# A change to a kernel

A Trainium2 kernel in Tile. Each change is traced through the code before it is run; then its result is given, and at the end why.

## The inputs

From the reference program:

~~~python
kernel_name = 'mk_gnn_preln_d1_gnn_r8_07dfc9'
def setup_inputs(seed: int=0):
    np.random.seed(seed)
    _w = jnp.asarray
    def _rec_inputs():
        import jax
        import jax.numpy as jnp
        _gk = jax.random.key(seed)
        x = -8.776e-05 + 1 * jax.random.normal(jax.random.fold_in(_gk, 1), (2500, 256), jnp.float32)
        src = jax.random.randint(jax.random.fold_in(_gk, 2), (80000,), 0, 2500, jnp.int32)
        dst = jax.random.randint(jax.random.fold_in(_gk, 3), (80000,), 0, 2500, jnp.int32)
        _o = jnp.argsort(dst, stable=True)
        src = src[_o]
        dst = dst[_o]
        return (x, src, dst)
    x, src, dst = _rec_inputs()
    def _L0_gnn_setup():
        import jax, jax.numpy as jnp
        import numpy as np
        N = 2500
        E = 40000
        DIN = 256
        DOUT = 256
        L = 3
        def _edge_conv(x, src, dst, W, b):
            xi = x[dst]
            xj = x[src]
            m = jnp.concatenate([xi, xj - xi], axis=-1) @ W + b
            s = jax.ops.segment_sum(m, dst, num_segments=N)
            cnt = jax.ops.segment_sum(jnp.ones((dst.shape[0],), m.dtype), dst, num_segments=N)
            return s / jnp.maximum(cnt, 1.0)[:, None]
        key = jax.random.key(seed)
        ks = jax.random.split(key, 4 + 2 * L)
        x = jax.random.normal(ks[0], (N, DIN), dtype=jnp.float32)
        edge_index = jax.random.randint(ks[1], (2, E), 0, N, dtype=jnp.int64)
        scale = 0.05
        inp = {'x': x, 'edge_index': edge_index}
        din = DIN
        for l in range(L):
            inp[f'W{l}'] = jax.random.normal(ks[2 + l], (2 * din, DOUT), dtype=jnp.float32) * scale
            inp[f'b{l}'] = jnp.zeros((DOUT,), dtype=jnp.float32)
            din = DOUT
        cat_dim = DIN + L * DOUT
        inp['Wf'] = jax.random.normal(ks[2 + L], (cat_dim, DOUT), dtype=jnp.float32) * scale
        inp['bf'] = jnp.zeros((DOUT,), dtype=jnp.float32)
        return inp
    _L0_gnn_all = _L0_gnn_setup()
    _L0_gnn_in = {k: v for k, v in _L0_gnn_all.items() if k in ('W0', 'b0', 'W1', 'b1', 'W2', 'b2', 'Wf', 'bf')}
    del _L0_gnn_all
    return {'x': x, 'src': src, 'dst': dst, 'L0_gnn_W0': _L0_gnn_in['W0'], 'L0_gnn_b0': _L0_gnn_in['b0'], 'L0_gnn_W1': _L0_gnn_in['W1'], 'L0_gnn_b1': _L0_gnn_in['b1'], 'L0_gnn_W2': _L0_gnn_in['W2'], 'L0_gnn_b2': _L0_gnn_in['b2'], 'L0_gnn_Wf': _L0_gnn_in['Wf'], 'L0_gnn_bf': _L0_gnn_in['bf']}
~~~

## The kernel

This version passes the check below. Parts that the changes do not touch are left out, as marked.

~~~python
from contextlib import ExitStack
import concourse.bass as bass
import concourse.tile as tile
from concourse import mybir
from concourse.masks import make_identity
from concourse._compat import with_exitstack
F32 = mybir.dt.float32
I32 = mybir.dt.int32
AF = mybir.ActivationFunctionType
OP = mybir.AluOpType
PSUM = bass.MemoryType.PSUM
DRAM = bass.MemoryType.DRAM
@with_exitstack
def general(ctx: ExitStack, tc: tile.TileContext, x, src, dst, Ws, bs, Wf, bf, out):
    nc = tc.nc
    P = 128
    N, D = x.shape
    E = src.shape[0]
    NT = (N + P - 1) // P
    NP = NT * P
    LAST = N - (NT - 1) * P
    L = len(Ws)
    DC = D // P
    NCH = E // P
    J = 5
    NB = NCH // J
    EB = J * P
    G = 512
    NG = NP // G
    TG = G // P
    KL = 5
    CELLS = NP * NP
# ... lines 33 to 35 left out
    const = ctx.enter_context(tc.tile_pool(name="const", bufs=1))
    dram = ctx.enter_context(tc.tile_pool(name="dram", bufs=1, space=DRAM))
    ps_big = ctx.enter_context(tc.tile_pool(name="ps_big", bufs=2, space=PSUM))
# ... lines 39 to 41 left out
    at = dram.tile([CELLS + EB, 1], F32, name="at")
# ... lines 43 to 56 left out
    ident = const.tile([P, P], F32, name="ident")
    make_identity(nc, ident)
    ones = const.tile([P, 1], F32, name="ones")
    nc.vector.memset(ones, 1.0)
    acc = const.tile([P, NT, D], F32, name="acc")
# ... lines 62 to 67 left out
    def row_of(v, name):
        t = const.tile([P, D], F32, name=name)
        nc.scalar.dma_start(t, bass.AP(tensor=v.tensor, offset=v.offset, ap=[[0, P], [1, D]]))
        return t
    wf_sb = const.tile([P, (L + 1) * DC, D], F32, name="wf_sb")
    nc.scalar.dma_start(wf_sb, Wf.rearrange("(c p) d -> p c d", p=P))
    bf_sb = row_of(bf, "bf_sb")
    w_sb, b_sb = [], []
    for l in range(L):
        w = const.tile([P, 2 * DC, D], F32, name=f"w{l}")
        nc.scalar.dma_start(w, Ws[l].rearrange("(c p) d -> p c d", p=P))
        w_sb.append(w)
        b_sb.append(row_of(bs[l], f"b{l}"))
# ... lines 81 to 87 left out
    for j in range(J):
        nc.vector.tensor_scalar(weight[:, j, :], order, float(j * P), BIG, op0=OP.is_lt, op1=OP.mult)
        nc.vector.tensor_scalar(weight[:, j, :], weight[:, j, :], 1.0, None, op0=OP.add)
    key = bpool.tile([P, NCH], F32, name="key")
    nc.vector.scalar_tensor_tensor(key, src_i, float(NP), dst_i, op0=OP.mult, op1=OP.add)
    past = bpool.tile([P, NB, J], F32, name="past")
# ... lines 94 to 102 left out
    def count_block(b):
# ... lines 104 to 108 left out
        for j in range(J):
            c = b * J + j
            junk = bwork.tile([P, EB], F32, name="junk", bufs=1)
            nc.vector.scalar_tensor_tensor(junk, row[:, :EB], key[:, c:c + 1], weight[:, j, :],
                                           op0=OP.is_equal, op1=OP.mult, accum_out=found[:, j:j + 1])
        cell = bwork.tile([P, J], F32, name="cell")
        nc.vector.scalar_tensor_tensor(cell, found, BIG, past[:, b, :], op0=OP.is_lt, op1=OP.mult)
# ... lines 116 to 118 left out
        for j in range(J):
            d = nc.gpsimd.indirect_dma_start(
                out=at[:, :], out_offset=bass.IndirectOffsetOnAxis(ap=cell_i[:, j:j + 1], axis=0),
                in_=found[:, j:j + 1], in_offset=None, compute_op=OP.add)
            for o in adds:
                tc.declare_no_dep(d.ins, o.ins, reason="distinct cells within a block")
            behind(d)
            adds.append(d)
        latest[:] = adds
    h = [const.tile([P, NT, D], F32, name=f"h{i}") for i in range(2)]
    hT = const.tile([P, DC, NP], F32, name="hT")
    def take(l, t):
# ... lines 131 to 134 left out
        nc.scalar.copy(hT[:, :, t * P:(t + 1) * P], pt)
        pf = ps_one.tile([P, D], F32, name="pf")
        for c in range(DC):
            nc.tensor.matmul(pf, hT[:, c, t * P:(t + 1) * P], wf_sb[:, l * DC + c, :],
                             start=(c == 0), stop=(c == DC - 1))
        nc.vector.tensor_add(acc[:, t, :], acc[:, t, :], pf)
        if l == L:
            n = P if t < NT - 1 else LAST
            nc.scalar.dma_start(out[t * P:t * P + n, :], acc[:n, t, :])
    def normalize(t):
# ... lines 145 to 149 left out
        nc.vector.tensor_scalar(rs, mv[:, 1:2], 1e-5, None, op0=OP.add)
# ... lines 151 to 153 left out
        nc.vector.tensor_scalar(n, acc[:, t, :], mv[:, 0:1], rs, op0=OP.subtract, op1=OP.mult)
        nc.scalar.activation(h[0][:, t, :], n, AF.Relu)
        nc.vector.tensor_add(acc[:, t, :], acc[:, t, :], bf_sb)
    wd = [const.tile([P, DC, D], F32, name=f"wd{l}") for l in range(L)]
    for b in range(NB):
        count_block(b)
        if b == 0:
            for l in range(L):
# ... lines 162 to 166 left out
    counts = at[0:CELLS, :].rearrange("(k p n) o -> p k (n o)", p=P, n=NP)
    stream = ctx.enter_context(tc.tile_pool(name="stream", bufs=4))
    some = const.tile([P, NT], F32, name="some")
    share = const.tile([P, NT], F32, name="share")
    def group(l, g):
        hl, hn = h[l % 2], h[(l + 1) % 2]
        pa = ps_big.tile([P, 2, G], F32, name="big")
        if l == 0:
            total = work.tile([P, G], F32, name="total")
        for q in range(0, NT, KL):
            a = stream.tile([P, KL, G], F32, name="a")
            behind(nc.sync.dma_start(a, counts[:, q:q + KL, g * G:(g + 1) * G]))
            for k in range(q, q + KL):
                for c in range(DC):
                    nc.tensor.matmul(pa[:, c, :], hl[:, k, c * P:(c + 1) * P], a[:, k - q, :],
# ... lines 182 to 188 left out
        nc.vector.tensor_copy(agg[:, 0, :], pa[:, 0, :])
        nc.scalar.copy(agg[:, 1, :], pa[:, 1, :])
# ... lines 191 to 198 left out
        for s in range(TG):
            t = g * TG + s
            pm = ps_mix.tile([P, 2, D], F32, name="pm")
            for c in range(DC):
                nc.tensor.matmul(pm[:, 0, :], hT[:, c, t * P:(t + 1) * P], wd[l][:, c, :],
# ... lines 204 to 209 left out
            nc.vector.scalar_tensor_tensor(m, pm[:, 1, :], share[:, t:t + 1], m, op0=OP.mult, op1=OP.add)
            nc.scalar.activation(hn[:, t, :], m, AF.Relu, scale=some[:, t:t + 1])
            take(l + 1, t)
    for l in range(L):
# ... lines 214 to 217 left out
class InOrder:
    def __init__(self, tc, engine):
        self.tc, self.engine = tc, engine
# ... lines 221 to 226 left out
def run(it):
    for _ in it:
        pass
def weave(one, n_one, two, n_two):
    i = j = 0
    while one is not None or two is not None:
# ... lines 233 to 240 left out
def chain(*its):
    for it in its:
        yield from it
@with_exitstack
def by_windows(ctx: ExitStack, tc: tile.TileContext, x, src, dst, Ws, bs, Wf, bf, out, missing):
    nc = tc.nc
    PE, DVE, ACT, POOL, SP = nc.tensor, nc.vector, nc.scalar, nc.gpsimd, nc.sync
    PEo, DVEo, POOLo, ACTo, SPo = (InOrder(tc, e) for e in (PE, DVE, POOL, ACT, SP))
    P = 128
    N, D = x.shape
    E = src.shape[0]
    NT = (N + P - 1) // P
    NP = NT * P
    LAST = N - (NT - 1) * P
    L = len(Ws)
    DC = D // P
    R = E // P
    W = 6
    CH = 2
    S = 8
    CAP = CH * P
    SKIP = 2
    NW = -(-N // W)
    NV = NW * W
    WG = (NW + P - 1) // P
    IN_LAST = NW - (WG - 1) * P
# ... lines 267 to 273 stand in the diff
    while sum(GWS) < NW:
        GWS.append(min(84, NW - sum(GWS)))
    G = max(GWS) * W
    GS = G
    NG = len(GWS)
    Q = NT // 2
    BY_TURNS = [k for b in range(0, NT, 5) for i in (0, 1) for k in range(b + i, b + 5, 2)]
    assert NT == 2 * Q
    PAD = 96
    assert W <= S - 2 and NT * S <= 256
    MORE = 4 - R % 4
    HR = (R + MORE) // 2
    assert NP <= 4096 and HR <= 512
    assert E == P * R and N <= NV <= NP and BW * NB <= 512 and G <= 512 and CAP <= 256
    assert E + P < 2 ** 24 and LAST <= PAD < P - 1 and D == DC * P
    const = ctx.enter_context(tc.tile_pool(name="const", bufs=1))
    dram = ctx.enter_context(tc.tile_pool(name="wdram", bufs=1, space=DRAM))
    wpool = ctx.enter_context(tc.tile_pool(name="wpool", bufs=2))
    first_layer = ctx.enter_context(ExitStack())
    early = first_layer.enter_context(tc.tile_pool(name="early", bufs=1))
    hot = first_layer.enter_context(tc.tile_pool(name="hot", bufs=2))
    head = [ctx.enter_context(ExitStack()) for _ in range(2)]
    ps_z = head[0].enter_context(tc.tile_pool(name="ps_z", bufs=4, space=PSUM, side="right"))
    ps_t = head[1].enter_context(tc.tile_pool(name="ps_t", bufs=2, space=PSUM))
    ps = [head[1].enter_context(tc.tile_pool(name="ps_c", bufs=2, space=PSUM))]
    def bank():
        return ps[-1].tile([P, 512], F32, name="bank")
    acc = const.tile([P, NT, D], F32, name="acc")
    hT = const.tile([P, DC, NP], F32, name="hT")
    zh = const.tile([P, 2, Q * D + 32], F32R, name="zh")
    zl = const.tile([P, 2, Q * D + 32], F32R, name="zl")
    key_m = early.tile([P, NW, CH, REP], BF16, name="key_m")
    key_n = early.tile([P, NW, CH, REP], BF16, name="key_n")
    away = early.tile([P, WG, CAP], BF16, name="away")
# ... lines 308 to 314 stand in the diff
    iota_m = const.tile([P, P], BF16, name="iota_m")
    iota_n = const.tile([P, NB], BF16, name="iota_n")
    deg = const.tile([P, WG, W], F32, name="deg")
    gsum = const.tile([P, WG, W + 2], F32, name="gsum")
    nc_ = const.tile([P, W + 2], F32, name="nc_")
    deg_b = const.tile([P, WG, W], BF16, name="deg_b")
    lim = const.tile([P, WG], F32, name="lim")
    below = const.tile([P, WG], F32, name="below")
    const.tile([P, 16], F32, name="between")
    pairs = [(0, 1), (2, 3)]
    alone = NG - 1
    assert NG == 5
    a_dram = [dram.tile([P, NT, GS], BF16, name=f"a_dram{g}") for g in range(NG)]
    apools = [first_layer.enter_context(tc.tile_pool(name="apool0", bufs=1))]
    pre = ctx.enter_context(ExitStack())
    pp = pre.enter_context(tc.tile_pool(name="pre", bufs=1))
    pw = pre.enter_context(tc.tile_pool(name="prework", bufs=2))
    shift = pp.tile([P, P + 1], F32, name="shift")
# ... lines 333 to 338 left out
    dst_i = pp.tile([P, R], I32, name="dst_i")
    ACTo.dma_start(dst_i, dst_rows)
    DVE.memset(acc[:, NT - 1, :], 0.0)
    xr = x[0:(NT - 1) * P, :].rearrange("(k p) d -> p k d", p=P)
    def load_x(queue, a, b):
        queue.dma_start(acc[:, a:min(b, NT - 1), :], xr[:, a:min(b, NT - 1), :])
        if b == NT:
            queue.dma_start(acc[:LAST, NT - 1, :], x[(NT - 1) * P:N, :])
    chunks = [(0, 2), (2, 6), (6, 12), (12, NT)]
    load_x(SPo, *chunks[0])
    load_x(SPo, *chunks[1])
    load_x(ACTo, *chunks[2])
# ... lines 351 to 365 stand in the diff
    load_x(SPo, *chunks[3])
    load_wf(0, SPo)
    load_wt(0, SPo)
    lim_i = pp.tile([P, WG], I32, name="lim_i")
    POOLo.iota(lim_i[:, :WG - 1], pattern=[[P * W, WG - 1]], base=0, channel_multiplier=W)
    POOLo.iota(lim_i[:, WG - 1:], pattern=[[0, 1]], base=NP, channel_multiplier=0)
    POOLo.iota(lim_i[:IN_LAST, WG - 1:], pattern=[[0, 1]], base=(WG - 1) * P * W, channel_multiplier=W)
    limr_i = pp.tile([P, WG * P], I32, name="limr_i")
    POOLo.iota(limr_i[:, :NW], pattern=[[W, NW]], base=0, channel_multiplier=0)
    POOLo.iota(limr_i[:, NW:], pattern=[[0, WG * P - NW]], base=NP, channel_multiplier=0)
    row_i = pp.tile([P, MORE], I32, name="row_i")
    POOLo.iota(row_i, pattern=[[0, MORE]], base=-P, channel_multiplier=1)
    make_identity(nc, ident)
    im_i = pp.tile([P, NT * S], I32, name="im_i")
# ... lines 380 to 382 left out
    nc_i = pp.tile([P, W + 2], I32, name="nc_i")
    POOL.iota(nc_i, pattern=[[-1, W + 2]], base=0, channel_multiplier=0)
    def load_b(l, queue=SP):
        queue.dma_start(brow[PAD:PAD + 1, l % 2, :], bs[l].rearrange("(o d) -> o d", o=1))
# ... lines 387 to 392 left out
    warm = pp.tile([P, 1], F32, name="warm")
    ACTo.activation(warm, ones, AF.Sqrt)
    idle = pp.tile([P, 512], BF16, name="idle")
# ... lines 396 to 399 left out
    def warmed(to):
        for _ in range(cold[0]):
# ... lines 402 to 404 left out
    limr = pp.tile([P, WG * P], F32, name="limr")
    first = pp.tile([P, 1], F32, name="first")
    after = pp.tile([P, 1], F32, name="after")
    behind = pp.tile([P, WG * P], F32, name="behind")
    pick = pp.tile([P, WG * P], F32R, name="pick")
    dst_r = pp.tile([P, R + MORE], F32R, name="dst_r")
    base = pp.tile([P, 2, WG], F32, name="base")
    unlim = pp.tile([P, WG], F32, name="unlim")
    start_f = pp.tile([P, WG], F32, name="start_f")
    start_i = pp.tile([P, WG], I32, name="start_i")
# ... lines 415 to 418 left out
    rest = pp.tile([1, 2, CAP], I32, name="rest")
    def lengthen():
        for i, of in enumerate((src, dst)):
            DVEo.memset(rest[:, i, :], -i)
            SPo.dma_start(longer[i][0:E, :].rearrange("(p c) o -> p (c o)", p=16),
                          of.rearrange("(p c) -> p c", p=16))
            SPo.dma_start(longer[i][E:, :].rearrange("(p c) o -> p (c o)", p=1), rest[:, i, :])
# ... lines 426 to 429 left out
    def limits():
        DVEo.tensor_copy(lim, lim_i)
        DVEo.tensor_copy(limr, limr_i)
        DVEo.tensor_scalar(below, lim, -1.0, 1.0, op0=OP.mult, op1=OP.add)
        DVEo.tensor_scalar(unlim, lim, -1.0, 0.5, op0=OP.mult, op1=OP.add)
        DVEo.tensor_scalar(after, row_i[:, 0:1], -1.0, float(2 ** 20), op0=OP.is_ge, op1=OP.mult)
# ... lines 436 to 440 left out
    def find_next():
        ahead.append(warmed(bank()))
# ... lines 443 to 445 left out
        DVEo.tensor_scalar(behind, limr, after, None, op0=OP.is_gt)
        DVEo.scalar_tensor_tensor(pick, limr, first, behind, op0=OP.is_gt, op1=OP.subtract)
    row = pp.tile([P, WG], F32, name="row")
# ... lines 449 to 452 left out
    def count_half(i, o):
        pr = picked.pop((i, o))
        junk = pp.tile([P, HR], BF16, name="junk1")
        ACTo.activation(junk, pr[:, :HR], AF.Sign, bias=unlim[:, i:i + 1], accum_out=base[:, o, i:i + 1])
        if o == 0:
            ACTo.copy(row[:, i:i + 1], pr[:, 0:1])
    def search(i, j):
        sl = slice(i, j)
        DVEo.tensor_add(base[:, 0, sl], base[:, 0, sl], base[:, 1, sl])
        DVEo.tensor_scalar(start_f[:, sl], row[:, sl], float(R), float(HR + P * R - MORE), op0=OP.mult, op1=OP.add)
        DVEo.scalar_tensor_tensor(start_f[:, sl], base[:, 0, sl], -0.5, start_f[:, sl], op0=OP.mult, op1=OP.add)
# ... lines 464 to 467 left out
    def get_edges(i):
        es = pp.tile([P, CAP], I32, name=f"es{i}")
        ed = pp.tile([P, CAP], I32, name=f"ed{i}")
        for t, of in ((ed, dst_e), (es, src_e)) if i < WG - 1 else ((ed, longer[1]), (es, longer[0])):
            POOLo.indirect_dma_start(
                out=t, out_offset=None, in_=of,
                in_offset=bass.IndirectOffsetOnAxis(ap=start_i[:, i:i + 1], axis=0))
        edges[i] = es, ed
    parts = {}
    def key_parts(i):
# ... lines 478 to 480 left out
        ACTo.activation(away[:, i, :], ed, AF.Relu, bias=below[:, i:i + 1])
        DVEo.scalar_tensor_tensor(away[:, i, P:], away[:, i, P:], float(SKIP + 1), away[:, i, P:],
                                  op0=OP.is_ge, op1=OP.mult)
        parts[i] = [lo_i]
    def key_low(i):
        km = pw.tile([P, CAP], BF16, name="km")
        ACTo.copy(km, parts[i][0])
        parts[i][0] = km
    def key_high(i):
        es = edges[i][0]
        hi_i = es if i < WG - 1 else pp.tile([P, CAP], I32, name="hi_i")
        DVEo.tensor_scalar(hi_i, es, ~(P - 1), 4, op0=OP.bitwise_and, op1=OP.logical_shift_right)
        kn = pw.tile([P, CAP], BF16, name="kn")
        DVEo.scalar_tensor_tensor(kn, away[:, i, :], float(W + 1), hi_i, op0=OP.min, op1=OP.add)
        parts[i].append(kn)
    def key_turn(i):
        pt = bank()
        for q, k in enumerate(parts[i]):
            for j in range(CH):
                PEo.matmul(pt[:, q * CAP + j * P:q * CAP + (j + 1) * P], k[:, j * P:(j + 1) * P], ident_b,
                          start=True, stop=True)
        parts[i] = pt
    def key_copy(i, q):
        n = min(P, NW - i * P)
        to = (key_m, key_n)[q]
        ACTo.copy(to[:, i * P:i * P + n, :, :].rearrange("p n j r -> p j n r"),
                  parts[i][:, q * CAP:(q + 1) * CAP].rearrange("p (j n) -> p j n", j=CH)[:, :, :n]
                  .unsqueeze(3).to_broadcast([P, CH, n, REP]))
    def degrees(i):
        for q in range(W + 2):
            junk = hot.tile([P, CAP], BF16, name="junk2")
            ACTo.activation(junk, away[:, i, :], AF.Relu, bias=nc_[:, q:q + 1], accum_out=gsum[:, i, q:q + 1])
            yield
        DVEo.scalar_tensor_tensor(deg[:, i, :], gsum[:, i, 1:W + 1], -2.0, gsum[:, i, 0:W], op0=OP.mult, op1=OP.add)
        DVEo.tensor_add(deg[:, i, :], deg[:, i, :], gsum[:, i, 2:W + 2])
        DVEo.tensor_copy(deg_b[:, i, :], deg[:, i, :])
        yield
        yield
        yield
        yield
        for w0 in range(0, min(P, NW - i * P), P // 2):
            n = min(P // 2, NW - i * P - w0)
            pc = bank()
            for c in range(W):
                PEo.matmul(pc[:, :n * W].rearrange("p (w c) -> p w c", c=W)[:, :, c],
                          deg_b[:, i, c:c + 1].to_broadcast([P, P]), ident_b[:, w0:w0 + n], start=True, stop=True)
            to = (i * P + w0) * W
            ACTo.copy(cnt[:, to:to + n * W], pc[:, :n * W])
            yield
    def shares():
# ... lines 531 to 533 left out
        found = hot.tile([P, 1], F32, name="found")
# ... lines 535 to 539 left out
        yield
        some = hot.tile([P, NT], F32, name="some")
# ... lines 542 to 545 left out
        yield
    mv = pp.tile([P, NT, 2], F32, name="mv")
    rs = pp.tile([P, NT], F32, name="rs")
    off = pp.tile([P, NT], F32, name="off")
    def stats(q):
        t0, t1 = 2 * q, 2 * q + 2
        sts = {}
        for t in range(t0, t1 + 1):
            if t < t1:
                sts[t] = pw.tile([P, 6], F32, name="st", bufs=3)
# ... lines 556 to 558 left out
    def spread(q, p):
        DVEo.tensor_scalar(rs[:, 2 * q:2 * p], mv[:, 2 * q:2 * p, 1], 1e-5, None, op0=OP.add)
    def roots(q, p):
        ACTo.activation(rs[:, 2 * q:2 * p], rs[:, 2 * q:2 * p], AF.Sqrt)
    def scales(q, p):
        t0, t1 = 2 * q, 2 * p
        DVEo.reciprocal(rs[:, t0:t1], rs[:, t0:t1])
        DVEo.scalar_tensor_tensor(off[:, t0:t1], mv[:, t0:t1, 0], -1.0, rs[:, t0:t1], op0=OP.mult, op1=OP.mult)
    def normalize(q):
        for t in (2 * q, 2 * q + 1):
            h = acc[:, t, :]
            if q == 0 and t == 0:
                DVEo.tensor_scalar(h, h, rs[:, t:t + 1], off[:, t:t + 1], op0=OP.mult, op1=OP.add)
            elif q >= 2:
                POOLo.tensor_scalar(h, h, rs[:, t:t + 1], off[:, t:t + 1], op0=OP.mult, op1=OP.add)
            else:
                ACTo.activation(h, h, AF.Identity, bias=off[:, t:t + 1], scale=rs[:, t:t + 1])
# ... lines 576 to 581 left out
    def take_turned(q):
        ACTo.activation(hT[:, :, 2 * q * P:(2 * q + 2) * P].rearrange("p c (i n) -> p i c n", i=2),
                        turned.pop(q).rearrange("p (i c n) -> p i c n", i=2, c=DC), AF.Relu)
    def product(q, w):
        to = pz[q, w is wfs[0]] = warmed(ps_z.tile([P, DC * D], F32, name="pz"))
        for i in range(2):
            t = 2 * q + i
            for c in range(DC):
                PEo.matmul(to[:, i * D:(i + 1) * D], hT[:, c, t * P:(t + 1) * P], w[:, c, :],
                           start=(c == 0), stop=(c == DC - 1))
    zf0 = pp.tile([P, D], F32, name="zf0")
    def with_b():
        DVEo.tensor_add(zf0, pz[Q - 1, False][:, D:], brow[:, 0, :])
    def split_high(q):
        t, p = 2 * q, pz[q, False]
        if q == Q - 1:
            ACTo.copy(tile_of(zh, t), p[:, :D])
            ACTo.copy(tile_of(zh, t + 1), zf0)
        else:
            ACTo.copy(pair_of(zh, q), p.rearrange("p (i d) -> p i d", i=2))
# ... lines 602 to 608 left out
    def first_final(q):
        ACTo.copy(acc[:, 2 * q:2 * q + 2, :], pz.pop((q, True)).rearrange("p (i d) -> p i d", i=2))
    def add_x(a, b):
        full = min(b, NT - 1)
        POOLo.dma_start(acc[:, a:full, :], xr[:, a:full, :], accum_op=OP.add)
        if b == NT:
            POOLo.dma_start(acc[:LAST, NT - 1, :], x[(NT - 1) * P:N, :], accum_op=OP.add)
    def group_of(g):
        return sum(GWS[:g]) * W, GWS[g] * W
    def touched(g):
        c0, n = group_of(g)
        return [t for t in range(NT) if (t + 1) * P > c0 and t * P < c0 + n]
    def new_a(g):
        return apools[g % 2].tile([P, NT, GS], F32R, name="a")
    windows = [(g, s, min(BW, GWS[g] - s)) for g in range(NG) for s in range(0, GWS[g], BW)]
    ones_of = {}
    def compare(b):
        if b >= len(windows) or b in ones_of:
            return
        g, s, nb = windows[b]
# ... lines 629 to 636 stand in the diff
                (one_n[:, :nb, NB:], iota_n[:, NB - N1:], key_n[:, w0:w0 + nb, 1, :])):
            to = one.rearrange("p k (m r) -> p k m r", r=REP)
# ... lines 639 to 651 stand in the diff
            PEo.matmul(pb[:, (w + 1) * NB - N1:(w + 1) * NB], one_m[:, w * CH + 1, :], one_n[:, w, NB:],
                       start=False, stop=True)
    def take_counts(b, a):
        _, s, nb = windows[b]
        ACTo.copy(
            a[:, :, s * W:(s + nb) * W].rearrange("p t (w c) -> p t w c", c=W),
            counted.pop(b)[:, :nb * NB].rearrange("p (w c t) -> p t w c", w=nb, c=W))
    def build(g, a):
        bs = [b for b in range(len(windows)) if windows[b][0] == g]
        for i in range(0, len(bs), TURN):
            for b in bs[i:i + TURN]:
# ... lines 663 to 670 stand in the diff
        if n < GS:
            DVEo.memset(a[:, :, n:].bitcast(F32), 0.0)
        ACTo.copy(a[PAD:PAD + 1, NT - 1, :n], cnt[PAD:PAD + 1, c0:c0 + n])
        for t in range(0, NT, 5):
            POOLo.dma_start(a_dram[g][:, t:t + 5, :], a[:, t:t + 5, :].bitcast(F32))
        if g == 0:
            for t in range(0, NT, 5):
                add_x(t, t + 5)
        yield
    def by_count(g):
# ... lines 681 to 691 stand in the diff
        last = {}
        for kind, i in units:
            last.update({o: (kind, i, o) for o in (range(DC) if kind == 0 else ways[i][:1])})
        for kind, i in units:
            if kind == 0:
                for o in range(DC):
                    for z in (zh, zl):
                        unit[0] = PE.matmul(pa[o][:, :n], tile_of(z, i)[:, o * P:(o + 1) * P], a[:, i, :n],
                                            start=(i == 0 and z is zh),
# ... lines 701 to 708 stand in the diff
    groups = [(0, 1), (1, 2), (2, 4), (4, 8), (8, Q)]
    a = new_a(0)
    acts = {
        "lim": limits, "first": find_first, "next": find_next, "pick": find_rows,
        "long": lengthen,
        "dstr": lambda: ACTo.copy(dst_r[:, MORE:], dst_i),
        "pk": lambda i: pick_half(i // 10, i % 10), "sg": lambda i: count_half(i // 10, i % 10),
        "se": lambda i: search(*((0, 1), (1, WG))[i]), "ge": get_edges,
        "ka": key_parts, "km": key_low, "kb": key_high, "kt": key_turn,
        "k1": lambda i: key_copy(i, 0), "k2": lambda i: key_copy(i, 1),
        "io": small_numbers, "ws": lambda: DVEo.tensor_sub(ws[0][0], ws[0][0], ws[0][1]),
        "st": stats, "rs": lambda g: spread(*groups[g]), "sq": lambda g: roots(*groups[g]),
        "sc": lambda g: scales(*groups[g]), "N": normalize, "T": turn, "R": take_turned,
        "Z": lambda q: product(q, ws[0][1]), "V": lambda q: with_b(), "H": split_high, "L": split_low,
        "F": lambda q: product(q, wfs[0]), "G": first_final,
        "B": compare, "C": counts, "E": lambda b: take_counts(b, a),
        "warm": keep_warm,
    }
    order = """
        long warm8 lim io first next dstr st0 rs0 sq0 pick sc0 warm7 N0 pk00 sg00 pk01 st1 T0 pk11 R0 sg01 st4 rs1 sq1 Z0 pk30 se0
        sg11 sc1 pk20 N1 st5 sg30 ge0 T1 st6 R1 F0 sg20 pk21 st7 pk10 H0 F1 rs3 st3 sq3 sc3 G0 st9
# ... lines 730 to 734 left out
        F9 B11 B12 C11 G8 E10 C12 R4 E12 E11 B13 F5 B14 C13 R3 B15 C14 E13 E14 L8 B16 Z3 G9 B17 C15 C16 H3 E15
        G5 B18 F3 C17 E16 C18 F4 E17 B19 C19 Z4 L3 G3 B20 E18 C20 B21 F2 E19 B22 H4 E20 L4 G4 B23 G2 B24 ws
    """
    def perform(order):
        for name in order.split():
            act = name if name in acts else name[:2] if name[:2] in ("k1", "k2") else name.rstrip("0123456789")
            acts[act](*([int(name[len(act):])] if name != act else []))
    perform(order)
    head[1].close()
    banks_of = ctx.enter_context(ExitStack())
    ps_left = banks_of.enter_context(tc.tile_pool(name="ps_left", bufs=4, space=PSUM))
    head[0].close()
    ps_right = banks_of.enter_context(tc.tile_pool(name="ps_right", bufs=4, space=PSUM))
    ps.append(ps_right)
    pre.close()
# ... lines 750 to 759 stand in the diff
    DOWN = 1.0 - 0.5 / E12
    splits, coming = {}, []
    def block():
        return ready.tile([P, 2, 512], F32R, name="block")
    def flat(l):
        return raws[l].rearrange("p c t d -> p c (t d)") if l < L else wfs[l]
    class Split:
        def __init__(self, q, parts):
            h = hT[:, :, 2 * q * P:(2 * q + 2) * P]
            high, low, across = self.parts = [p.rearrange("p (c n) -> p c n", c=DC) for p in parts]
            ACTo.activation(high, h, AF.Copy, scale=DOWN)
            DVEo.tensor_sub(low, h, high.bitcast(F32))
# ... lines 772 to 780 stand in the diff
            for c in range(DC):
                DVEo.scalar_tensor_tensor(self.rest[c], self.raw[:, c, :], C1, self.parts[0][:, c, :].bitcast(F32),
                                            op0=OP.mult, op1=OP.subtract)
        def across(self):
            for c in range(DC):
                ACTo.activation(self.parts[1][:, c, :], self.rest[c], AF.Copy, scale=E12)
            for c in range(DC):
                DVEo.scalar_tensor_tensor(self.rest[c], self.parts[0][:, c, :].bitcast(F32), -1.0 / E12, self.rest[c],
                                            op0=OP.mult, op1=OP.add)
# ... lines 790 to 795 stand in the diff
        coming.append(Forms(flat(1), [flat(1)[:, c, :] for c in range(DC)]))
        coming[0].high()
        coming[0].low()
        yield
        coming[0].across()
        coming[0].last()
        yield
        for q in range(2):
            two = [block().rearrange("p c n -> p (c n)") for _ in range(2)]
            Split(q, [two[0][:, :2 * D], two[0][:, 2 * D:], two[1][:, :2 * D]])
            yield
# ... lines 807 to 817 stand in the diff
            left = -(-len([b for b in windows if b[0] == g + 1]) // TURN)
# ... lines 819 to 827 stand in the diff
            if u in at:
                next(one)
# ... lines 830 to 836 stand in the diff
                by_count(g + 1)
        run(extra)
        if g + 1 < NG:
            run(finish(g + 1, a1))
            a = a1
        extra = chain(degrees(g + 2) if g + 2 < WG else ())
    first_layer.close()
    turn_of = [0, 0]
    def next_bank(i, n):
        turn_of[i] += 1
        return (ps_right if (turn_of[i] - 1) % n < 4 else ps_left).tile([P, 512], F32, name="bank")
    def bank():
        return next_bank(0, 6)
    def any_bank():
        return next_bank(1, 8)
    tmps = ctx.enter_context(tc.tile_pool(name="tmps", bufs=6))
    stage = ctx.enter_context(tc.tile_pool(name="stage", bufs=4))
    late = ctx.enter_context(tc.tile_pool(name="late", bufs=1))
# ... lines 855 to 869 left out
    def times(to, split, i, forms):
        for c in range(DC):
            for k in range(3):
                PEo.matmul(to, split.parts[k][:, c, i * P:(i + 1) * P], forms.parts[k][:, c, :],
                           start=(c == 0 and k == 0), stop=(c == DC - 1 and k == 2))
    def add_to_acc(t, po):
        DVEo.scalar_tensor_tensor(acc[:, t, :], po, share[:, t:t + 1], acc[:, t, :], op0=OP.mult, op1=OP.add)
    class Nodes:
        def __init__(self, l, q):
            self.l, self.q, self.two = l, q, (2 * q, 2 * q + 1)
# ... lines 880 to 883 left out
        def parts(self):
            q = self.q
            self.zf = tmp()
            for i, t in enumerate(self.two):
                part, pz = self.zf[:, i * D:(i + 1) * D], self.banks[i][:, :D]
                if t == NT - 1:
                    DVEo.scalar_tensor_tensor(part, pz, share[:, t:t + 1], brow[:, self.l % 2, :],
                                              op0=OP.mult, op1=OP.add)
                else:
                    ACTo.activation(part, pz, AF.Copy, scale=share[:, t:t + 1])
            both = self.zf.rearrange("p (h d) -> p h d", h=2)
            ACTo.copy(pair_of(zh, q), both)
            DVEo.tensor_sub(pair_of(zl, q), both, pair_of(zh, q).bitcast(F32))
            for i, t in enumerate(self.two):
                add_to_acc(t, self.banks[i][:, D:])
        def combine(self):
            self.raw = tmp()
            combine(self.raw.rearrange("p (s n) -> p s n", s=4), self.zf.rearrange("p (s n) -> p s n", s=4))
        def sums(self):
            ACTo.copy(sums_of(sh, self.q), self.raw)
            DVEo.tensor_sub(sums_of(sl, self.q), self.raw, sums_of(sh, self.q).bitcast(F32))
# ... lines 905 to 908 left out
    class Pair:
        def __init__(self, l, i):
            self.l, self.i = l, i
            self.one, self.two = (slice(c0, c0 + n) for c0, n in map(group_of, pairs[i]))
            self.bank, self.r = {}, {}
        def load(self, c):
            st = stage.tile([P, 8 * GS], BF16, name="staged").rearrange("p (g t n) -> p g t n", g=2, n=GS)
            for i, g in enumerate(pairs[self.i]):
                SPo.dma_start(st[:, i, :, :], a_dram[g][:, 4 * c:4 * c + 4, :])
            return st
        def make(self, c, what, st, made):
            to = made[what] = block()[:, :, :GS]
            b11, b21, b12, b22 = (st[:, g, h::2, :] for g in range(2) for h in range(2))
            if what[0] == "b":
                ACTo.copy(to, {"b11": b11, "b21": b21, "b22": b22}[what])
            elif what == "r1":
                DVEo.tensor_add(b12, b11, b12)
                ACTo.copy(to, b12)
            elif what == "r2":
                DVEo.tensor_add(b22, b12, b22)
                ACTo.copy(to, b22)
# ... lines 930 to 933 left out
        def own_sum(self, i):
            one, two, r = self.one, self.two, self.r
            if i == 0:
                r["r1"] = tmp()[:, :GS]
                DVEo.tensor_add(r["r1"], hT[:, 0, one], hT[:, 0, two])
            elif i == 1:
                r["r2"] = tmp()[:, :GS]
                DVEo.tensor_add(r["r2"], r["r1"], hT[:, 1, two])
            elif i == 2:
                r["r3"] = tmp()[:, :GS]
                DVEo.tensor_sub(r["r3"], hT[:, 0, one], r["r2"])
            elif i == 3:
                r["r4"] = tmp()[:, :GS]
                DVEo.tensor_add(r["r4"], r["r2"], hT[:, 1, one])
        def multiply(self, c, part, what, made):
            if c == 0:
                self.bank[what] = any_bank()[:, :GS]
            to = self.bank[what]
            if c == Q // 2 - 1:
                if part[0] == "x":
                    w = ws[self.l][0][:, part[2], part[1] * P:(part[1] + 1) * P]
                else:
                    w = wsum[:, part[1], :]
                m = {"b11": hT[:, 0, self.one], "b21": hT[:, 1, self.one], "b22": hT[:, 1, self.two]}.get(what)
                PEo.matmul(to, w, self.r[what] if m is None else m, start=False, stop=False)
            for k, j in enumerate((2 * c, 2 * c + 1)):
                for z in range(2):
                    unit[0] = PEo.matmul(to, part_of(part, z, j), made[what][:, k, :],
                                         start=(c == 0 and k == 0 and z == 0),
                                         stop=(c == Q // 2 - 1 and k == 1 and z == 1))
        def take(self, what):
            m, one, two = self.bank.pop(what), self.one, self.two
            if what == "b11":
                self.e1 = tmp()[:, :GS]
                ACTo.copy(self.e1, m)
            elif what == "b21":
                DVEo.tensor_add(hT[:, 0, one], m, self.e1)
            elif what == "b22":
                self.f = tmp()[:, :GS]
                DVEo.tensor_sub(self.f, self.e1, m)
            elif what == "r1":
                self.e5 = tmp()[:, :GS]
                ACTo.copy(self.e5, m)
                DVEo.tensor_add(self.f, m, self.f)
            elif what == "r2":
                self.v = tmp()[:, :GS]
                DVEo.tensor_add(self.v, m, self.e1)
                DVEo.tensor_add(hT[:, 0, two], m, self.f)
            elif what == "r3":
                DVEo.tensor_add(self.v, m, self.v)
                DVEo.tensor_add(hT[:, 1, two], self.v, self.e5)
                ACTo.activation(hT[:, :, two], hT[:, :, two], AF.Relu, scale=-1.0)
            else:
                DVEo.tensor_add(hT[:, 1, one], m, self.v)
                ACTo.activation(hT[:, :, one], hT[:, :, one], AF.Relu)
    class Alone:
        def __init__(self, l, order):
            self.l, self.order = l, order
            self.c0, self.n = group_of(alone)
            self.to = [ps_left.tile([P, 512], F32, name="bank")[:, :self.n] for _ in range(DC)]
            self.blocks = {}
        def make(self, p):
            q = self.order[p]
            to = self.blocks[p] = block()
            ACTo.copy(to[:, :, :GS], loaded[p // 2][:, q % 2 * 2:q % 2 * 2 + 2, :])
        def multiply(self, p):
            block = self.blocks.pop(p)
            for i in range(2):
                t = 2 * self.order[p] + i
                for o in range(DC):
                    for z in (zh, zl):
                        unit[0] = PEo.matmul(self.to[o], tile_of(z, t)[:, o * P:(o + 1) * P], block[:, i, :self.n],
                                             start=False, stop=False)
        def own(self, o, c):
            PEo.matmul(self.to[o], ws[self.l][0][:, c, o * P:(o + 1) * P],
                       hT[:, c, self.c0:self.c0 + self.n], start=(c == 0), stop=(c == DC - 1))
        def end(self):
            for o in range(DC):
                self.own(o, 1)
            for o in range(DC):
                ACTo.activation(hT[:, o, self.c0:self.c0 + self.n], self.to[o], AF.Relu)
    loaded = {}
    def load_alone(k, order):
        c = order[2 * k] // 2
        st = stage.tile([P, 8 * GS], BF16, name="staged").rearrange("p (t n) -> p t n", n=GS)[:, :4, :]
        SPo.dma_start(st, a_dram[alone][:, 4 * c:4 * c + 4, :])
        loaded[k] = st
    def steps_of(l):
        steps, loads = [], []
        for p in Pair(l, 0), Pair(l, 1):
            for c in range(5):
                loads.append((p, c))
                made = {}
                for part, what in SEVEN:
                    steps.append((len(loads) - 1, p, c, part, what, made))
        return steps, loads
    class Stream:
        def __init__(self, l):
            self.l = l
            self.steps, self.loads = steps_of(l)
            self.loaded, self.n = [], 0
        def load(self, upto):
            while len(self.loaded) < min(upto, len(self.loads)):
                p, c = self.loads[len(self.loaded)]
                self.loaded.append(p.load(c))
        def make(self, upto):
            while self.n < min(upto, len(self.steps)):
# ... lines 1041 to 1061 left out
    for l in range(1, L):
# ... lines 1063 to 1100 left out
        after = orders[l + 1]
        def tick(n):
# ... lines 1103 to 1112 left out
            if n == 64:
                raw = flat(l + 1)
# ... lines 1115 to 1141 left out
def gnn_kernel(tc: tile.TileContext, x, src, dst, Ws, bs, Wf, bf, out):
    nc = tc.nc
    with tc.tile_pool(name="flag", bufs=1) as flag:
# ... lines 1145 to 1151 left out
def kernel(**inputs):
# ... lines 1153 to 1163 left out
    shape = tuple(inputs["x"].shape)
# ... lines 1165 to 1171 left out
~~~

## The check

Each version is built for the chip and then run in the instruction-level simulator with its race detector on. The run must end, and the outputs must be finite and agree with the reference within bounds. A version can fail by a data race, a semaphore race, a deadlock, NaN or inf, wrong values, a read of memory that it has not written, or a refusal by the build. The simulator fills memory that was never written with NaN and refuses most reads of bytes that still belong to an earlier tile. Tile gives a tile its slot at its first write; tiles of one tag take their slots in the order in which the code first writes them, while other ready work may be reordered; a deadlock over slots is found when the kernel is built. The race detector takes semaphore waits and drains, with what follows from them, as order. Queue order serves between TensorE's matmuls and transposes, except in the row-tile case below; on another engine it does not order a compute instruction's write after an earlier compute instruction's read, whatever the distance. It also counts as data races, when nothing orders them, two engines on one PSUM bank and 32-partition quadrant, reads included; two matmuls from different row tiles of one tiling mode into one bank and quadrant; and two Pool instructions in which different Q7 cores both read or both write the same 16 partitions, the cores being counted from each operand's start partition. A wait on an engine's compute instruction covers its earlier compute instructions. Most reads of SBUF or PSUM bytes last written under another tensor's name are refused, padding included.

## Change 1, to the kernel above

~~~diff
--- before.py
+++ after.py
@@ -267,7 +267,7 @@
     NB = NT * W
     N1 = NT * (W - SKIP)
     BW = 4
-    TURN = 3
+    TURN = 2
     REP = 2
     AHEAD = 4
     GWS = []
@@ -308,7 +308,6 @@
     cnt = early.tile([P, NP], BF16, name="cnt")
     share = const.tile([P, NT], F32, name="share")
     brow = const.tile([P, 2, D], F32, name="brow")
-    bf_sb = const.tile([P, D], F32, name="bf_sb")
     ones = const.tile([P, 1], F32, name="ones")
     ones_b = const.tile([1, 1], BF16, name="ones_b")
     ident_b = const.tile([P, P], BF16, name="ident_b")
@@ -351,15 +350,19 @@
     ws = [None] * L
     wfs = [None] * (L + 1)
     raws = [None] * (L + 1)
+    raw_pools = [pp]
+    def new_raw(l):
+        raws[l] = raw_pools[-1].tile([P, DC, 2, D], F32, name="wbf", bufs=1)
     def load_wb(l, queue=SP):
-        raws[l] = wpool.tile([P, DC, 2, D], F32, name="wbf", bufs=1)
-        ws[l] = wpool.tile([P, DC, D], F32, name="wt"), raws[l][:, :, 0, :]
+        new_raw(l)
+        ws[l] = (wts[l] if l == 1 else wpool.tile([P, DC, D], F32, name="wt")), raws[l][:, :, 0, :]
         queue.dma_start(ws[l][1], Ws[l][D:2 * D, :].rearrange("(c p) d -> p c d", p=P))
+    wts = [None] * L
     def load_wt(l, queue=SP):
-        queue.dma_start(ws[l][0], Ws[l][0:D, :].rearrange("(c p) d -> p c d", p=P))
+        queue.dma_start(wts[l] if l == 1 else ws[l][0], Ws[l][0:D, :].rearrange("(c p) d -> p c d", p=P))
     def load_wf(l, queue=SP):
         if l == L:
-            raws[l] = wpool.tile([P, DC, 2, D], F32, name="wbf", bufs=1)
+            new_raw(l)
         wfs[l] = raws[l][:, :, 1, :]
         queue.dma_start(wfs[l], Wf[l * D:(l + 1) * D, :].rearrange("(c p) d -> p c d", p=P))
     load_wb(0, SPo)
@@ -629,8 +632,8 @@
         w0 = sum(GWS[:g]) + s
         two = b > 0 and b + 1 < len(windows) and windows[b + 1][0] == g
         nb += windows[b + 1][2] if two else 0
-        one_m = hot.tile([P, 2 * BW * CH, P], BF16, name="one_m", bufs=3)
-        one_n = hot.tile([P, 2 * BW, NB + N1], BF16, name="one_n", bufs=3)
+        one_m = hot.tile([P, 2 * BW * CH, P], BF16, name="one_m", bufs=2)
+        one_n = hot.tile([P, 2 * BW, NB + N1], BF16, name="one_n", bufs=2)
         for one, iota, keys_ in (
                 (one_m[:, :nb * CH, :], iota_m, key_m[:, w0:w0 + nb, :, :].rearrange("p w j r -> p (w j) r")),
                 (one_n[:, :nb, :NB], iota_n, key_n[:, w0:w0 + nb, 0, :]),
@@ -639,13 +642,19 @@
             DVEo.tensor_tensor(
                 to, iota.rearrange("p (m r) -> p m r", r=REP).unsqueeze(1).to_broadcast(list(to.shape)),
                 keys_.unsqueeze(2).to_broadcast(list(to.shape)), op=OP.is_equal)
-        ones_of[b] = one_m, one_n
+        ones_of[b] = one_m, one_n, one_m
         if two:
-            ones_of[b + 1] = one_m[:, BW * CH:, :], one_n[:, BW:, :]
-    counted = {}
+            ones_of[b + 1] = one_m[:, BW * CH:, :], one_n[:, BW:, :], one_m
+    counted, done = {}, set()
+    def top_up():
+        while len(ones_of) < len(windows):
+            if len({id(ones_of[b][2]) for b in ones_of if b not in done}) >= 2:
+                break
+            compare(len(ones_of))
     def counts(b):
+        done.add(b)
         _, s, nb = windows[b]
-        one_m, one_n = ones_of[b]
+        one_m, one_n, _ = ones_of[b]
         pb = counted[b] = bank()
         for w in range(nb):
             PEo.matmul(pb[:, w * NB:(w + 1) * NB], one_m[:, w * CH, :], one_n[:, w, :NB], start=True, stop=False)
@@ -663,8 +672,7 @@
                 counts(b)
             for b in bs[i:i + TURN]:
                 take_counts(b, a)
-            for b in bs[i:i + TURN]:
-                compare(b + AHEAD)
+            top_up()
             yield
     def finish(g, a):
         c0, n = group_of(g)
@@ -681,11 +689,12 @@
         c0, n = group_of(g)
         for o in range(DC):
             DVEo.tensor_mul(hT[:, o, c0:c0 + n], hT[:, o, c0:c0 + n], cnt[:, c0:c0 + n])
+        split_own(g, 0)
     unit = [None]
     def layer(l, g, a, own, PE=PE, ACT=ACT):
         c0, n = group_of(g)
         pa = [ps_left.tile([P, 512], F32, name="bank") for _ in range(DC)]
-        ways = [(o, c) for o in range(DC) for c in range(DC)]
+        ways = [(o, c) for c in range(DC) for o in range(DC)]
         units = [(0, k) for k in BY_TURNS]
         for i, u in enumerate(own):
             units.insert(u + i, (1, i))
@@ -701,8 +710,11 @@
                                             stop=(z is zl and last[o] == (kind, i, o)))
             else:
                 o, c = ways[i]
-                unit[0] = PE.matmul(pa[o][:, :n], ws[l][0][:, c, o * P:(o + 1) * P], hT[:, c, c0:c0 + n],
-                                    start=False, stop=(last[o] == (kind, i, o)))
+                for k in range(3):
+                    unit[0] = PE.matmul(pa[o][:, :n], own_forms[0].parts[k][:, c, o * P:(o + 1) * P], own_parts[c][k],
+                                        start=False, stop=(k == 2 and last[o] == (kind, i, o)))
+                if i == DC - 1:
+                    split_own(g, 1)
             yield
         for o in range(DC):
             ACT.activation(hT[:, o, c0:c0 + n], pa[o][:, :n], AF.Relu)
@@ -750,10 +762,8 @@
     second = ctx.enter_context(ExitStack())
     apools.append(second.enter_context(tc.tile_pool(name="apool1", bufs=1)))
     def later_loads():
-        load_wb(1, SPo)
+        wts[1] = wpool.tile([P, DC, D], F32, name="wt")
         load_wt(1, SPo)
-        load_wf(1, SPo)
-        SPo.dma_start(bf_sb, bass.AP(tensor=bf.tensor, offset=bf.offset, ap=[[0, P], [1, D]]))
         yield
     E12 = 4096.0
     C1 = 1.0 + 1.0 / E12
@@ -772,9 +782,9 @@
             DVEo.scalar_tensor_tensor(across, low.bitcast(F32), -E12, high.bitcast(F32), op0=OP.mult, op1=OP.add)
             splits[q] = self
     class Forms:
-        def __init__(self, raw, rest):
+        def __init__(self, raw, rest, parts=None):
             self.raw, self.rest = raw, rest
-            self.parts = [block()[:, :, :raw.shape[2]] for _ in range(3)]
+            self.parts = parts or [block()[:, :, :raw.shape[2]] for _ in range(3)]
         def high(self):
             ACTo.activation(self.parts[0], self.raw, AF.Copy, scale=C1 * DOWN)
         def low(self):
@@ -790,6 +800,21 @@
         def last(self):
             for c in range(DC):
                 ACTo.activation(self.parts[2][:, c, :], self.rest[c], AF.Copy, scale=1.0 / C1)
+    own_forms, own_parts = [], {}
+    def forms_of_own():
+        parts = [hot.tile([P, DC, D], F32R, name=f"own_w{k}", bufs=1) for k in range(3)]
+        f = Forms(ws[0][0], [ws[0][0][:, c, :] for c in range(DC)], parts)
+        own_forms.append(f)
+        for step in f.high, f.low, f.across, f.last:
+            step()
+            yield
+    def split_own(g, c):
+        c0, n = group_of(g)
+        h = hT[:, c, c0:c0 + n]
+        high, low, across = own_parts[c] = [hot.tile([P, GS], F32R, name=f"own_h{k}", bufs=1)[:, :n] for k in range(3)]
+        ACTo.activation(high, h, AF.Copy, scale=DOWN)
+        DVEo.tensor_sub(low, h, high.bitcast(F32))
+        DVEo.scalar_tensor_tensor(across, low.bitcast(F32), -E12, high.bitcast(F32), op0=OP.mult, op1=OP.add)
     def first_forms():
         DVEo.tensor_sub(ws[1][0], ws[1][0], ws[1][1])
         yield
@@ -807,11 +832,10 @@
         for t in range(0, NT, 5):
             DVEo.tensor_add(acc[:, t:t + 5, :], acc[:, t:t + 5, :], bf_sb.unsqueeze(1).to_broadcast([P, 5, D]))
             yield
-    LATE = [NT] * 4
-    extra = chain(degrees(0), finish(0, a), later_loads(), degrees(1))
+    extra = chain(degrees(0), forms_of_own(), finish(0, a), later_loads(), degrees(1))
     for g in range(NG):
         at = {}
-        own = LATE
+        own = [12, 12, 15, 15] if g == 0 else [4, 4, 9, 9]
         if g + 1 < NG:
             a1 = new_a(g + 1)
             one = build(g + 1, a1)
@@ -819,9 +843,14 @@
             units = NT + DC * DC
             at = {(i + 1) * (units - 1) // left - 1 for i in range(left)}
             if g:
-                own = [u + 1 - i for i, u in enumerate(sorted(at)[1:5])]
+                own = [sorted(at)[j] + 1 for j in (1, 2, 5, 6)]
         else:
             second.close()
+            raw_pools.append(ctx.enter_context(tc.tile_pool(name="raw", bufs=1, side="right")))
+            bf_sb = raw_pools[-1].tile([P, D], F32, name="bf_sb")
+            load_wb(1, SPo)
+            load_wf(1, SPo)
+            SPo.dma_start(bf_sb, bass.AP(tensor=bf.tensor, offset=bf.offset, ap=[[0, P], [1, D]]))
             ready = ctx.enter_context(tc.tile_pool(name="ready", bufs=7, side="right"))
             extra = chain(shares(), first_forms())
         for u, _ in enumerate(layer(0, g, a, own, PEo, ACTo)):
@@ -830,7 +859,7 @@
             next(extra, None)
             if g == 0 and u % 2:
                 next(extra, None)
-            if g == 0 and u == NT // 2 + 3:
+            if g == 0 and u == NT // 2:
                 by_count(0)
             if u == NT - 1 and g + 1 < NG:
                 run(extra)
~~~

### Trace

1. Hunks in diff order.
 - `TURN` 3 to 2: windows per build step, PSUM banks per step.
 - `bf_sb` leaves `const` (1024 B).
 - `new_raw`, `wts`: tag `wbf` (4096 B) moves from `wpool` to `pp`, later to a pool `raw`. `wt` for l=1 is taken separately.
 - `one_m`, `one_n`: `bufs` 3 to 2.
 - `ones_of` gains a third entry. `done` and `top_up` replace `compare(b + AHEAD)`.
 - `by_count` ends with `split_own(g, 0)`.
 - `layer`: `ways` reordered, own product becomes three F32R matmuls, `split_own(g, 1)` after i=1.
 - `later_loads` keeps only `wts[1]`.
 - `Forms` takes `parts`. New `forms_of_own`, `split_own`, tags `own_w0..2`, `own_h0..2` in `hot`.
 - `extra`, `own` positions, loads at the last group, and `by_count(0)` at u=10.

2. Sizes. NW = ceil(2500/6) = 417, so `GWS` = 84, 84, 84, 84, 81, NG = 5 and GS = 504. With `BW` 4 each group has 21 windows, 105 in all. `TURN` 2 gives `left` = 11, and `build` yields 11 times. units = 24, so `at` = 1,3,5,7,9,11,13,15,17,19,22: eleven `next(one)` calls, no StopIteration. `sorted(at)[6]` exists.

3. Do two slots of `one_m` suffice in the string `order`? In the printed tail, B13 follows C12, so pair (11,12) is consumed. B15 (15,16) comes with (13,14) live: two. B17 follows C14, B19 follows C16, B21 follows C18 and C20, and B23 follows C20. At the end (21,22) and (23,24) are live. No printed point needs three. The left-out lines hold the earlier B and C names; those cannot be checked.

4. `top_up`, first trip: `ones_of` has keys 0..24, and 0..20 are done if the string counts each. `counts(21)`, `counts(22)` leave one live tile, so `compare(25)` makes (25,26), two live, break. Middle: after 39 and 40, only 41 (alone, since 42 is of group 2) is live, and `compare(42)` makes (42,43). After 41 it makes (44,45). Last: 104 is alone and `len(ones_of) < len(windows)` ends the loop. The `id` is of the kept `one_m`, so it cannot be reused. A new tile is written only after the matmuls of the old one have been emitted. No slot cycle follows. Two `bank()` tiles per turn fit the four of `ps_right`.

5. Are the own forms written before the first read in group 0? Own positions with `units.insert(u + i, ...)`: 12, 13, 17, 18. `next(extra)` runs once per u, twice at odd u. `degrees(0)` yields 8 + 4 + 2 = 14 times. After u=10 there have been 11 + 5 = 16 nexts, so both halves of `cnt` for windows 0..127 are emitted; group 0 needs windows 0..83. Thus `by_count(0)` at u=10 reads written bytes. Nexts 15, 16, 17, 18 are high, low, across, last; the 18th falls at u=11. Unit 12 then reads all three `own_w` tiles. This closes exactly, with no trip to spare.

6. Does the later `finish(0, a)` miss its reader? It is next 19, at u=12, and writes `a[PAD:PAD + 1, NT - 1, :n]`. In `BY_TURNS` the last block is 15,17,19,16,18, so k=19 is item 17, and after four insertions it is unit 21. The write precedes it.

7. `own_h` has one slot per tag. Could a split overwrite parts still wanted? `split_own(g, 1)` follows i=1, the second reader of the c=0 parts, since `ways` is now (0,0),(1,0),(0,1),(1,1). `by_count(g + 1)` is at u = 19. Own positions: g=0 12,13,17,18; g=1..3 `own` = 4,6,12,14, so 4,7,14,17; g=4 4,5,11,12. All four readers are emitted before u=19. Without that order the next split would wait on matmuls queued behind it; it does not.

8. `split_own(g, 1)` reads `hT[:, 1, ...]` after `by_count` scaled both halves, and the Relu write of that range comes at the layer's end. `by_count(1)` runs after `run(extra)`, so `degrees(1)` is complete. `degrees(2)` is in the next `extra`, before `by_count(2)`, which needs windows to 251 (under 384). Group 3 needs to 335.

9. Are the values right? With C = C1, r = Cw − f0, E = E12: H·f0 + L·E·r + (H − E·L)(r − f0/E)/C = (H + L)(f0 + r)/C = h·w. Part order 0,1,2 matches on both sides, as in `times`, and the identity is symmetric, so making the weight stationary is harmless. `Forms` in place on `ws[0][0]` reads `raw` in `high` and `low`, then overwrites it. The act `ws` formed the difference earlier, and the changed `layer` no longer reads it. Accumulation: `start` only at k=0, the first unit; own matmuls come with `start=False`, and `stop` only on the final one of each o. Both operands are F32R, n is 504 or 486, one bank. The Trainium skill on PSUM says such matmuls accumulate where the first one set the bits; here unit 0 covers the same columns.

10. `raws[0]` in `pp`: readers are Z, F and `ws` in `perform(order)`, before `pre.close()`. `ws[1]` and `wfs[1]` are built at g=4, and `first_forms` runs after that; both halves of `raws[1]` and `bf_sb` are loaded first. `wts[1]` takes the second `wt` slot, loaded in group 0. `second.close()` comes after layer 3 and `finish(3, ...)` were emitted, so the loads into its space have earlier releases to wait for.

11. Space with `apool1`: −1024 − 4096 − (4096 + 3200) + 3·2048 + 3·2016 = −224 B against a passing layout. At g=4: `raw` 5120 + `ready` 7·4096 = 33792, under the closed `apool1` of 20·504·4 = 40320. After `first_layer` closes, `raw` replaces `wbf` and `bf_sb` byte for byte. In the `pre` phase the growth is 4896 + 4096 − 5120 = 3872. There the question is whether `pp` + `prework` stay under the 40320 that `apool1` is known to fit. Printed `pp` tiles: shift 544, dst 2528 + 2528, wbf 4096, limr_i, limr, behind, pick 8192, es and ed 8192, rest 2048, hi_i 1024, zf0 1024, idle 1024, im_i 640, junk1 640, small ones about 700: near 33200. `prework` km, kn, st about 2150. That gives about 35300, leaving roughly 5 KB for tiles in left-out lines, which cannot be added up.

12. Forecast: the riskiest new access is the read of `own_forms[0].parts[2]` at unit 12 of group 0, closed by the 18th `next(extra, None)` at u=11. The one-slot `own_h` is closed by `own` ending before u = 19. No fault follows from the printed lines. What remains open is the hidden part of `order` with two slots and the `pre` space. A pass is expected.

Verdict before the run: it passes the check (chance of passing: 77 in 100).

### Result

The version passed the check.

## Why change 1 passed

A near version deadlocked:

~~~text
DeadlockException: Deadlock detected!
Tile one_m_1361 (needed by I-1363, InstTensorTensor from kernel.py::224) is waiting for a slot of tag 'one_m' (without tag= or offset=, a tile's tag is its name) of pool 'hot' (bufs=2); all of that tag's slots are held by one_m_1318, one_m_1323.
If the tiles on a line above must be live at the same time, raise bufs= for their tag or give some of them another tag.
  line 1190, in kernel: with _tile.TileContext(nc) as tc:
~~~

From that version to this one:

~~~diff
--- before.py
+++ after.py
@@ -643,11 +643,17 @@
                 to, iota.rearrange("p (m r) -> p m r", r=REP).unsqueeze(1).to_broadcast(list(to.shape)),
                 keys_.unsqueeze(2).to_broadcast(list(to.shape)), op=OP.is_equal)
-        ones_of[b] = one_m, one_n
+        ones_of[b] = one_m, one_n, one_m
         if two:
-            ones_of[b + 1] = one_m[:, BW * CH:, :], one_n[:, BW:, :]
-    counted = {}
+            ones_of[b + 1] = one_m[:, BW * CH:, :], one_n[:, BW:, :], one_m
+    counted, done = {}, set()
+    def top_up():
+        while len(ones_of) < len(windows):
+            if len({id(ones_of[b][2]) for b in ones_of if b not in done}) >= 2:
+                break
+            compare(len(ones_of))
     def counts(b):
+        done.add(b)
         _, s, nb = windows[b]
-        one_m, one_n = ones_of[b]
+        one_m, one_n, _ = ones_of[b]
         pb = counted[b] = bank()
         for w in range(nb):
@@ -667,6 +673,5 @@
             for b in bs[i:i + TURN]:
                 take_counts(b, a)
-            for b in bs[i:i + TURN]:
-                compare(b + AHEAD)
+            top_up()
             yield
     def finish(g, a):
~~~

The tightest place is the comparison tile at a group boundary. Each group has 21 windows, so window 41 holds a tile alone.

The near version deadlocked with `compare(b + AHEAD)`. The turn on 37, 38 issues `compare(41)` then `compare(42)`, back to back, which fits the ids `one_m_1318` and `one_m_1323`. The turn on 39, 40 then asks for (44,45) while 41 and (42,43) hold both slots. Likely that is `one_m_1361`; the message names no window.

The likely loop: that turn falls at u=19, before `next(extra, None)`. There `degrees(1)` puts its `deg` and `deg_b` operations on the Vector queue behind the stalled compare, and `run(extra)` puts matmuls reading `deg_b` on TensorE. `counts(41)`, the release awaited, is issued only at u=22, behind them.

`top_up` breaks when the windows not yet in `done` hold two distinct tiles. So 41 comes after 37, 38, then (42,43) after 39, 40, then (44,45) after 41. Every compare that `top_up` issues takes the slot of a tile whose readers are already emitted.

The rule is the message's: a tile waits for a slot of its tag, here `bufs=2`, until a holder is released. In-order queues turn that wait into a cycle. The simulator pass settles nothing about the chip.

The trace in hindsight. Step 4 decided it: recounting gives (25,26), then 42 only after 39 and 40, then (44,45) after 41, and "A new tile is written only after the matmuls of the old one have been emitted" is the true reason. It did not follow the Vector and TensorE queues through `degrees(1)`, where an early compare would close a loop.

The counts in steps 5 and 6 (18th `next` at u=11, k=19 at unit 21) and the −224 and 3872 bytes of step 11 recompute.

The early names of `order` (step 3) and the full `pre` sum (step 11) rested on left-out lines; the pass settles both for the build.

To carry over. When a change cuts a tag's slots under a fixed look-ahead, count live tiles at group boundaries, where a lone window takes a whole slot, and check that each new tile's predecessor has all its readers issued before it on queues that run in order.
